# A change to a kernel

A Trainium2 kernel in Tile for eight cores. Each change is traced through the code before it is run; then its result is given, and at the end why.

## The inputs

From the reference program:

~~~python
kernel_name = 'mk_xattn_seq_d2_seqx_r4_8c29da'
~~~

The reference program's inputs, by name, type and shape, before any split over the cores:

~~~text
x: bfloat16 [2, 512, 320]
ctx_768: bfloat16 [2, 1024, 192]
L0_xattn_w_q: bfloat16 [320, 320]
L0_xattn_w_k: bfloat16 [192, 320]
L0_xattn_w_v: bfloat16 [192, 320]
L0_xattn_w_k_dis: bfloat16 [192, 320]
L0_xattn_w_v_dis: bfloat16 [192, 320]
L0_xattn_w_out: bfloat16 [320, 320]
L0_xattn_b_out: bfloat16 [320]
L1_xattn_Wq: bfloat16 [320, 320]
L1_xattn_Wk: bfloat16 [192, 320]
L1_xattn_Wv: bfloat16 [192, 320]
L1_xattn_Wo: bfloat16 [320, 320]
L1_xattn_bo: bfloat16 [320]
~~~

## The kernel

This version passes the check below. Lines that stand in the diff are not repeated here, as marked.

~~~python
import contextlib
import concourse.bass as bass
from concourse import mybir
from concourse.kernels.custom_comms.operand import get_peer_info
from concourse.libnrt import PhysicalAddress, logical_to_physical_core_id
BF = mybir.dt.bfloat16
F32 = mybir.dt.float32
ALU = mybir.AluOpType
ACT = mybir.ActivationFunctionType
# ... lines 10 to 17 stand in the diff
        "ctx_768": ("core_a", None, None),
    }
def kernel(tc, ins, outs):
    nc = tc.nc
    out = outs[0]
    x, ctx = ins["x"], ins["ctx_768"]
    ctx0 = ctx[0, :, :]
    with (
        tc.tile_pool(name="const", bufs=1) as cp,
        tc.tile_pool(name="work", bufs=1) as wp,
        tc.tile_pool(name="pt", bufs=14) as ptp,
        tc.manual_schedule(),
        contextlib.ExitStack() as stack,
        contextlib.ExitStack() as kv_done,
    ):
        x_sb = cp.tile([128, 320], BF, name="x_sb")
        tok = cp.tile([128, 192], BF, name="tok")
        wq0 = cp.tile([112, 3, 320], BF, name="wq0")
        wkd = cp.tile([96, 2, 320], BF, name="wkd")
        wk0 = cp.tile([96, 2, 320], BF, name="wk0")
        wvd = cp.tile([96, 2, 320], BF, name="wvd")
        wv0 = cp.tile([96, 2, 320], BF, name="wv0")
        wout = cp.tile([80, 4, 320], BF, name="wout")
        ctx_sb = cp.tile([128, 2, 192], BF, name="ctx_sb")
# ... lines 42 to 48 stand in the diff
        v_sl = [cp.tile([128, 2, 20, 17], BF, name=f"v{d}") for d in range(4)]
        every = cp.tile([128, 8, 320], BF, name="every")
        kbd = cp.tile([80, 4, 2, 48], BF, name="kbd")
        vbd = cp.tile([80, 4, 2, 48], BF, name="vbd")
        def rows(eng, t, w):
            eng.dma_start(out=t[:, 0:2, 0:320], in_=w[0:224, :].rearrange("(c p) e -> p c e", p=112))
            eng.dma_start(out=t[0:96, 2, 0:320], in_=w[224:320, :])
        def dcs(eng, t, w):
# ... lines 57 to 63 stand in the diff
        nc.vector.memset(tok[32:64, :], 0.0)
        nc.vector.memset(b0[:], 0.0)
        nc.scalar.preload_act_table_set("natural_log_exp_and_others")
        quarter = nc.scalar.partition_id() % 4
        nc.sync.dma_start(out=x_sb[:], in_=x[0, :, :])
        nc.gpsimd.dma_start(out=tok[0:32, :], in_=ctx0[0:32, :])
        nc.gpsimd.dma_start(out=tok[32:48, :], in_=ctx0[1008:1024, :])
# ... lines 71 to 76 stand in the diff
        dcs(nc.sync, wvd, ins["L0_xattn_w_v_dis"])
        dcs(nc.sync, wv0, ins["L0_xattn_w_v"])
        nc.sync.dma_start(out=wout[:], in_=ins["L0_xattn_w_out"][:, :].rearrange("(c p) e -> p c e", p=80))
        nc.scalar.dma_start(out=ctx_sb[:], in_=ctx0[bass.ds(quarter * 256, 256), :].rearrange("(p b) c -> p b c", b=2))
        nc.sync.dma_start(out=b0[0:1, :], in_=ins["L0_xattn_b_out"][:].unsqueeze(0))
        nc.sync.dma_start(out=b0[1:2, :], in_=ins["L1_xattn_bo"][:].unsqueeze(0))
        dcs(nc.sync, wk1, ins["L1_xattn_Wk"])
        dcs(nc.sync, wv1, ins["L1_xattn_Wv"])
        rows(nc.sync, wq1, ins["L1_xattn_Wq"])
        mq = cp.tile([128, 8], F32, name="mq")
        nc.gpsimd.memset(mq[:], 1.0)
        nc.gpsimd.affine_select(out=mq[:], in_=mq[:], compare_op=ALU.is_ge, fill=0.0, base=0,
# ... lines 89 to 95 stand in the diff
                                pattern=[[0, 1]], channel_multiplier=1)
        nc.gpsimd.affine_select(out=mpar[:, 0:1], in_=mpar[:, 0:1], compare_op=ALU.is_ge, fill=0.0, base=39,
                                pattern=[[0, 1]], channel_multiplier=-1)
        b16 = cp.tile([96, 6], BF, name="b16")
        nc.gpsimd.memset(b16[:], 2.0)
        nc.gpsimd.memset(b16[:, 2:3], 1.0)
        nc.gpsimd.memset(b16[:, 5:6], 1.0)
        nc.gpsimd.affine_select(out=b16[:], in_=b16[:], compare_op=ALU.is_ge, fill=0.0, base=0,
# ... lines 104 to 112 stand in the diff
        nc.vector.memset(wk1[:, :, 320:384], 0.0)
        nc.vector.memset(wq1[:, :, 320:384], 0.0)
        nc.vector.memset(v_sl[0][:, :, :, 16:17], 1.0)
        def open_exchange():
# ... lines 117 to 142 stand in the diff
            return psX.tile(shape, dt, name="m", tag="m")
        with tc.tile_pool(name="psF", bufs=2, space=PS) as psF, tc.tile_pool(name="psG", bufs=4, space=PS) as psG:
            def fbank(shape, dt=F32):
                return psF.tile(shape, dt, name="f", tag="f")
            def bank(shape, dt=F32):
                return psG.tile(shape, dt, name="g", tag="g")
            junk = mbank([128, 512])
            def warm(n, cols=512):
                for _ in range(n):
                    nc.tensor.matmul(junk[:, 0:cols], lhsT=zero[:, 0:128], rhs=zero[:, 0:cols], start=True, stop=True)
            warm(4)
            for j, (e0, n) in enumerate(EC):
# ... lines 155 to 179 stand in the diff
                    for i, m in enumerate(ms):
                        for c in range(2):
                            nc.tensor.matmul(ps[:, i, ts, :], lhsT=w[:, c, m * 80:(m + 1) * 80],
                                             rhs=tokT[:, c, ts, :], start=c == 0, stop=c == 1)
                return ps
            def spread(eng, bd, hf, ps):
                ms = slice(2 * hf, 2 * hf + 2)
                ps = ps[:].rearrange("p m s t -> p m (s t)")
                if eng is nc.scalar:
                    nc.scalar.copy(bd[0:40, ms, 0, :], ps[0:40])
                    nc.scalar.mul(bd[:, ms, 1, :], ps, mpar[:, 1:2])
# ... lines 191 to 280 stand in the diff
                logical_to_physical_core_id(root + r, arm.node_id_4, trn_type="TRN2"), node_id=arm.node_id_4)
        def send(cc, arm, r, dst, src, sem):
            peer = get_peer_info(arm.pa, pa_of(arm, r))
            cc.remote_dma(dst, src, remote_sem=sem, pid=peer.peer_pid, routing_id=peer.peer_routing_id,
                          dma_engine_mask=peer.peer_dma_mask)
        def arrivals(arm, src, dst):
            return bin(get_peer_info(pa_of(arm, src), pa_of(arm, dst)).peer_dma_mask).count("1")
        def exchange(i):
            sl = (k_sl, v_sl)[i]
            inc = set()
            for arm in tc.SwitchCoreId([ET.Pool], n=128):
                rank = arm.logical % 8
                for d in (1, 2, 3):
                    to = rank // 4 * 4 + (rank + d) % 4
                    send(kv, arm, to, sl[d][:], sl[0][:], kv.sems[3 * i + d - 1])
                    inc.add(arrivals(arm, rank, to))
            (inc,) = inc
# ... lines 298 to 314 stand in the diff
                    nc.tensor.matmul(ps[:], lhsT=ctxT[:, c, b * 128:(b + 1) * 128], rhs=wv1[:, c, :],
                                     start=c == 0, stop=c == 1)
                nc.vector.tensor_copy(v_sl[0][:, b, :, 0:16], ps[:].rearrange("p (h d) -> p h d", d=16))
            res = None
            def residual(part):
                nonlocal res
                if part == 0:
                    res = mbank([128, 320])
# ... lines 323 to 424 stand in the diff
        ):
            def tmp(shape, dt=F32):
                return psB.tile(shape, dt, name="b", tag="b")
            sc = tmp([128, 24, 16])
            for m in range(4):
                nc.tensor.matmul(sc[:, 6 * m:6 * m + 6, :], lhsT=qt[:, m, :], rhs=kbd[:, m, :, :], start=True, stop=True)
            m0 = sp.tile([128, 24], F32, name="m0")
            e0 = sp.tile([128, 24, 16], F32, name="e0")
            pq = sp.tile([128, 24, 16], BF, name="pq")
            gate = sp.tile([128, 8, 3], F32, name="gate")
            nc.vector.memset(gate[:], 0.5)
            nc.vector.memset(gate[:, :, 2:3], 1.0)
            nc.vector.reduce_max(m0[:], sc[:], axis=mybir.AxisListType.X)
            nc.vector.tensor_tensor(e0[:], sc[:], m0[:].unsqueeze(2).broadcast_to([128, 24, 16]), op=ALU.subtract)
            nc.scalar.activation(e0[:], e0[:], ACT.Exp, scale=float(40 ** -0.5))
            nc.vector.reduce_sum(m0[:], e0[:], axis=mybir.AxisListType.X)
            nc.vector.reciprocal(m0[:], m0[:])
            nc.vector.tensor_tensor(m0[:], m0[:], gate[:].rearrange("p h g -> p (h g)"), op=ALU.mult)
            nc.vector.tensor_tensor(pq[:], e0[:], m0[:].unsqueeze(2).broadcast_to([128, 24, 16]), op=ALU.mult)
            p0s = sp.tile([96, 4, 128], BF, name="p0s")
            for m in range(4):
                t = tmp([96, 128], BF)
                nc.tensor.transpose(t[:], pq[:, 6 * m:6 * m + 6, :].rearrange("p g t -> p (g t)"), ident[:])
                nc.vector.tensor_copy(p0s[:, m, :], t[:])
            x1s = sp.tile([112, 3, 128], BF, name="x1s")
            for j, (c0, n) in enumerate(EC):
                t = tmp([112, 128])
                nc.tensor.matmul(t[0:n, :], lhsT=x_sb[:, c0:c0 + n], rhs=ident[:], start=True, stop=False)
                nc.tensor.matmul(t[0:n, :], lhsT=b0[:, c0:c0 + n], rhs=sel0[:], start=False, stop=False)
                for m in range(4):
                    nc.tensor.matmul(t[0:n, :], lhsT=vw[:, m, c0:c0 + n], rhs=p0s[:, m, :], start=False, stop=m == 3)
                nc.vector.tensor_copy(x1s[0:n, j, :], t[0:n, :])
            qs = sp.tile([128, 8, 128], BF, name="qs")
# ... lines 458 to 466 stand in the diff
                    q = tmp([128, 128])
                    for j, (c0, n) in enumerate(EC):
                        nc.tensor.matmul(q[:], lhsT=wq1[0:n, j, h * 16:h * 16 + 128], rhs=x1s[0:n, j, :],
                                         start=j == 0, stop=j == 2)
                    nc.vector.tensor_tensor(qs[:], q[:].unsqueeze(1).broadcast_to([128, 8, 128]),
                                            mq[:].unsqueeze(2).broadcast_to([128, 8, 128]), op=ALU.mult)
                sc = psA.tile([128, 4, 256], F32, name="sc")
                for d in range(4):
                    nc.tensor.matmul(sc[:, d, :], lhsT=qs[:, h % 8, :], rhs=k_sl[d][:, h // 8, :], start=True, stop=True)
                nc.vector.reduce_max(top[:], sc[:].rearrange("p d k -> p (d k)"), axis=mybir.AxisListType.X)
                nc.vector.tensor_scalar(top[:], top[:], -0.25, None, op0=ALU.mult)
                nc.scalar.activation(pr[:].rearrange("p b k -> p (b k)"), sc[:].rearrange("p d k -> p (d k)"), ACT.Exp,
                                     scale=0.25, bias=top[:])
                t = tmp([128, 8, 128], BF)
                for b in range(8):
                    nc.tensor.transpose(t[:, b, :], pr[:, b, :], ident[:])
                nc.vector.tensor_copy(prT[:], t[:])
                for b in range(8):
                    nc.tensor.matmul(o[:, h, :], lhsT=prT[:, b, :], rhs=v_sl[b // 2][:, b % 2, h, :],
# ... lines 486 to 513 stand in the diff
~~~

## The check

Each version is built for the chip and then run in the instruction-level simulator with its race detector on. The run must end, and the outputs must be finite and agree with the reference within bounds. A version can fail by a data race, a semaphore race, a deadlock, NaN or inf, wrong values, a read of memory that it has not written, or a refusal by the build. The simulator fills memory that was never written with NaN and refuses most reads of bytes that still belong to an earlier tile. Tile gives a tile its slot at its first write; tiles of one tag take their slots in the order in which the code first writes them, while other ready work may be reordered; a deadlock over slots is found when the kernel is built.

## Change 1, to the kernel above

~~~diff
--- before.py
+++ after.py
@@ -10,8 +10,8 @@
 ET = mybir.EngineType
 PS = bass.MemoryType.PSUM
 EC = [(0, 112), (112, 112), (224, 96)]
-SHIFT = 32.0
-LOW, HIGH = 1e-18, 1e25
+SHIFT = 48.0
+LOW, HIGH = 1e-33, 1e29
 def input_shard_spec():
     return {
         "x": ("core_a", ("core_b", "hbm"), None),
@@ -42,7 +42,7 @@
         wk1 = cp.tile([96, 2, 384], BF, name="wk1")
         wq1 = cp.tile([112, 3, 384], BF, name="wq1")
         wv1 = cp.tile([96, 2, 320], BF, name="wv1")
-        wo = cp.tile([128, 3, 320], BF, name="wo")
+        wo = cp.tile([128, 2, 2, 320], BF, name="wo")
         b0 = cp.tile([128, 320], BF, name="b0")
         sel0 = cp.tile([128, 128], BF, name="sel0")
         k_sl = [cp.tile([128, 3, 256], BF, name=f"k{d}") for d in range(4)]
@@ -57,7 +57,6 @@
             eng.dma_start(out=t[:, :, 0:320], in_=w[:, :].rearrange("(c p) e -> p c e", p=96))
         zero = cp.tile([128, 512], BF, name="zero")
         ones = cp.tile([128, 128], BF, name="ones")
-        ot = cp.tile([128, 3, 128], BF, name="ot")
         ident = cp.tile([128, 128], BF, name="ident")
         nc.vector.memset(zero[:], 0.0)
         nc.vector.memset(tok[64:128, :], 0.0)
@@ -71,6 +70,7 @@
         nc.gpsimd.memset(ident[:], 1.0)
         nc.gpsimd.affine_select(out=ident[:], in_=ident[:], compare_op=ALU.is_equal, fill=0.0, base=0,
                                 pattern=[[-1, 128]], channel_multiplier=1)
+        nc.gpsimd.memset(ctx_sb[0:1, 0, 0:1], 0.0)
         rows(nc.sync, wq0, ins["L0_xattn_w_q"])
         dcs(nc.sync, wkd, ins["L0_xattn_w_k_dis"])
         dcs(nc.sync, wk0, ins["L0_xattn_w_k"])
@@ -89,7 +89,7 @@
                                 pattern=[[-16, 8]], channel_multiplier=1)
         nc.gpsimd.affine_select(out=mq[:], in_=mq[:], compare_op=ALU.is_ge, fill=0.0, base=15,
                                 pattern=[[16, 8]], channel_multiplier=-1)
-        mqw = cp.tile([128, 8, 128], BF, name="mqw")
+        mqw = cp.tile([128, 8, 64], BF, name="mqw")
         mpar = cp.tile([80, 2], F32, name="mpar")
         nc.gpsimd.memset(mpar[:], 1.0)
         nc.gpsimd.affine_select(out=mpar[:, 1:2], in_=mpar[:, 1:2], compare_op=ALU.is_ge, fill=0.0, base=-40,
@@ -104,9 +104,10 @@
                                 pattern=[[-16, 6]], channel_multiplier=1)
         nc.gpsimd.affine_select(out=b16[:], in_=b16[:], compare_op=ALU.is_ge, fill=0.0, base=15,
                                 pattern=[[16, 6]], channel_multiplier=-1)
-        nc.vector.memset(vbd[:, 2:4, :, :], 0.0)
-        nc.vector.memset(ot[64:128, 0, :], 0.0)
-        nc.vector.memset(wo[64:128, 0, :], 0.0)
+        eps = cp.tile([128, 10, 33], BF, name="eps")
+        nc.vector.memset(eps[:], 0.0)
+        nc.vector.memset(eps[0:1, :, 16:17], 1e-36)
+        nc.vector.memset(wo[:, 1, :, :], 0.0)
         nc.vector.memset(ones[:], 1.0)
         nc.vector.memset(sel0[:], 0.0)
         nc.vector.memset(sel0[0:1, :], 1.0)
@@ -117,26 +118,31 @@
             nonlocal kv
             nc.gpsimd.memset(every[:].rearrange("p r e -> p (r e)").bitcast(F32), 0.0)
             kv = kv_done.enter_context(tc.collective(
-                replica_groups=[list(range(8))], sems=7,
+                replica_groups=[list(range(8))], sems=8,
                 shared_outs=[t[:] for d in (1, 2, 3) for t in (k_sl[d], v_sl[d])] + [every[:]]))
-            w1o = ins["L1_xattn_Wo"]
-            nc.gpsimd.dma_start(out=wo[0:64, 0, :], in_=w1o[0:64, :])
-            nc.gpsimd.dma_start(out=wo[:, 1:3, :], in_=w1o[64:320, :].rearrange("(c p) e -> p c e", p=128))
+            w1o = ins["L1_xattn_Wo"][:, :].rearrange("(r s d) e -> s r d e", s=2, d=16)
+            for par in range(2):
+                nc.gpsimd.dma_start(out=wo[:, 0, par, :], in_=w1o[par, 0:8])
+                nc.gpsimd.dma_start(out=wo[96:128, 1, par, :], in_=w1o[par, 8:10])
         kv = None
         xt = wp.tile([112, 3, 128], BF, name="xt")
         tokT = wp.tile([96, 2, 3, 16], BF, name="tokT")
         qt = wp.tile([80, 4, 128], BF, name="qt")
         e0t = wp.tile([96, 4, 128], BF, name="e0t")
-        r0 = wp.tile([128, 4, 6], BF, name="r0")
-        r16 = wp.tile([128, 4, 6, 16], BF, name="r16")
+        r0 = wp.tile([64, 2, 4, 6], BF, name="r0")
+        r16 = wp.tile([64, 2, 4, 6, 16], BF, name="r16")
         p0 = wp.tile([96, 4, 128], BF, name="p0")
         vw = wp.tile([96, 4, 320], BF, name="vw")
         ctxT = wp.tile([96, 2, 256], BF, name="ctxT")
         x1t = wp.tile([112, 3, 128], BF, name="x1t")
-        qbd = wp.tile([128, 5, 4, 128], BF, name="qbd")
-        def q1_mm(ps, m):
+        qbd = wp.tile([128, 5, 2, 256], BF, name="qbd")
+        q1s = wp.tile([128, 2, 3, 64], BF, name="q1s")
+        tot = wp.tile([128, 4], BF, name="tot")
+        def half(f):
+            return slice(64 * f, 64 * f + 64)
+        def q1_mm(ps, m, f):
             for j, (e0, n) in enumerate(EC):
-                nc.tensor.matmul(ps, lhsT=wq1[0:n, j, m * 128:(m + 1) * 128], rhs=x1t[0:n, j, :],
+                nc.tensor.matmul(ps, lhsT=wq1[0:n, j, m * 128:(m + 1) * 128], rhs=x1t[0:n, j, half(f)],
                                  start=j == 0, stop=j == 2)
         psX = stack.enter_context(tc.tile_pool(name="psX", bufs=2, space=PS))
         def mbank(shape, dt=F32):
@@ -155,25 +161,20 @@
                 xps = bank([112, 128], BF)
                 nc.tensor.transpose(xps[0:n, :], x_sb[:, e0:e0 + n], ident[:])
                 (nc.vector.tensor_copy if j == 1 else nc.scalar.copy)(xt[0:n, j, :], xps[0:n, :])
-            nc.scalar.copy(mqw[:], mq[:].unsqueeze(2).broadcast_to([128, 8, 128]))
+            nc.scalar.copy(mqw[:], mq[:].unsqueeze(2).broadcast_to([128, 8, 64]))
             open_exchange()
             warm(2, 128)
-            qps = [fbank([80, 2, 128]) for _ in range(2)]
-            def q0_mm(j, ms):
+            qps = [None, None]
+            def q0_mm(f, j):
                 n = EC[j][1]
-                for m in ms:
-                    nc.tensor.matmul(qps[m // 2][:, m % 2, :], lhsT=wq0[0:n, j, m * 80:(m + 1) * 80], rhs=xt[0:n, j, :],
-                                     start=j == 0 and m % 2 == 0, stop=j == 2 and m % 2 == 1, skip_group_check=True)
-            q0_mm(0, range(4))
-            q0_mm(1, range(4))
-            tps = bank([96, 2, 128], BF)
-            for c in range(2):
-                nc.tensor.transpose(tps[:, c, :], tok[:, c * 96:(c + 1) * 96], ident[:])
-            nc.vector.tensor_copy(tokT[:], tps[:, :, 0:48].rearrange("p c (s t) -> p c s t", t=16))
-            q0_mm(2, range(4))
-            nc.scalar.copy(qt[:, 0:2, :], qps[0][:])
-            nc.vector.tensor_copy(qt[:, 2:4, :], qps[1][:])
-            del qps
+                if j == 0:
+                    qps[f] = fbank([80, 4, 64])
+                for m in range(4):
+                    nc.tensor.matmul(qps[f][:, m, :], lhsT=wq0[0:n, j, m * 80:(m + 1) * 80], rhs=xt[0:n, j, half(f)],
+                                     start=j == 0 and m == 0, stop=j == 2 and m == 3, skip_group_check=True)
+                if j == 2:
+                    nc.scalar.copy(qt[:, :, half(f)], qps[f][:])
+                    qps[f] = None
             def tok_proj(wdis, wan, ms):
                 ps = bank([80, 2, 3, 16])
                 for w, ts in ((wdis, slice(0, 3, 2)), (wan, slice(1, 2))):
@@ -191,90 +192,131 @@
                 else:
                     eng.tensor_tensor(bd[:, ms, :, :], ps.unsqueeze(2).broadcast_to([80, 2, 2, 48]),
                                       mpar[:].unsqueeze(1).unsqueeze(3).broadcast_to([80, 2, 2, 48]), op=ALU.mult)
+            def s0_part(f, ms, bank=bank):
+                s = bank([96, len(ms), 64])
+                for i, m in enumerate(ms):
+                    nc.tensor.matmul(s[:, i, :], lhsT=kbd[:, m, :, :], rhs=qt[:, m, half(f)], start=True, stop=True)
+                nc.scalar.activation(e0t[:, ms[0]:ms[-1] + 1, half(f)], s[:], ACT.Exp, scale=float(40 ** -0.5))
+            def l_part(f, ms):
+                l = bank([64, len(ms), 6])
+                for i, m in enumerate(ms):
+                    nc.tensor.matmul(l[:, i, :], lhsT=e0t[:, m, half(f)], rhs=b16[:], start=True, stop=True)
+                sl = slice(ms[0], ms[-1] + 1)
+                with nc.allow_low_precision("bf16 softmax normaliser"):
+                    nc.vector.reciprocal(r0[:, f, sl, :], l[:])
+                return lambda: nc.vector.tensor_copy(
+                    r16[:, f, sl, :, :], r0[:, f, sl, :].unsqueeze(3).broadcast_to([64, len(ms), 6, 16]))
+            def rb_part(f, ms, bank):
+                rb = bank([96, len(ms), 64])
+                for i, m in enumerate(ms):
+                    nc.tensor.matmul(rb[:, i, :], lhsT=r16[:, f, m, :, :], rhs=ident[0:64, 0:64], start=True, stop=True)
+                sl = slice(ms[0], ms[-1] + 1)
+                nc.vector.tensor_tensor(p0[:, sl, half(f)], e0t[:, sl, half(f)], rb[:], op=ALU.mult)
+            def k1_chunk(m, bank, eng):
+                ps = bank([128, 256])
+                for c in range(2):
+                    nc.tensor.matmul(ps[:], lhsT=wk1[:, c, m * 128:(m + 1) * 128], rhs=ctxT[:, c, :],
+                                     start=c == 0, stop=c == 1)
+                (eng.copy if eng is nc.scalar else eng.tensor_copy)(k_sl[0][:, m, :], ps[:])
+            def vw_block(m):
+                ps = bank([96, 320])
+                nc.tensor.matmul(ps[:], lhsT=vbd[:, m, :, :], rhs=wout[:, m, :], start=True, stop=True)
+                nc.scalar.copy(vw[:, m, :], ps[:])
+            def x1_mm(ps, f, lhs, rhs, first=False, last=False):
+                for j in (0, 2, 1):
+                    e0, n = EC[j]
+                    nc.tensor.matmul(ps[j][0:n], lhsT=lhs(e0, n), rhs=rhs[:, half(f)], skip_group_check=True,
+                                     start=first and j != 2, stop=last and j != 0)
+            def x1_begin(ps, f):
+                x1_mm(ps, f, lambda e0, n: x_sb[:, e0:e0 + n], ident, first=True)
+                x1_mm(ps, f, lambda e0, n: b0[:, e0:e0 + n], sel0)
+            def x1_add(ps, f, m):
+                x1_mm(ps, f, lambda e0, n: vw[:, m, e0:e0 + n], p0[:, m, :], last=m == 3)
+            q0_mm(0, 0)
+            q0_mm(0, 1)
+            tps = bank([96, 2, 128], BF)
+            for c in range(2):
+                nc.tensor.transpose(tps[:, c, :], tok[:, c * 96:(c + 1) * 96], ident[:])
+            nc.vector.tensor_copy(tokT[:], tps[:, :, 0:48].rearrange("p c (s t) -> p c s t", t=16))
+            q0_mm(0, 2)
+            q0_mm(1, 0)
             spread(nc.vector, kbd, 0, tok_proj(wkd, wk0, (0, 1)))
             spread(nc.vector, kbd, 1, tok_proj(wkd, wk0, (2, 3)))
+            q0_mm(1, 1)
+            s0_part(0, (0, 1))
+            spread(nc.vector, vbd, 0, tok_proj(wvd, wv0, (0, 1)))
+            s0_part(0, (2, 3))
+            q0_mm(1, 2)
+            vps = tok_proj(wvd, wv0, (2, 3))
+            r16_0 = l_part(0, (0, 1))
+            vw_block(0)
+            spread(nc.vector, vbd, 1, vps)
+            del vps
+            r16_0()
+            vw_block(1)
+            r16_1 = l_part(0, (2, 3))
+            r16_1()
             cps = mbank([96, 2, 2, 128], BF)
             for c in range(2):
                 for b in range(2):
                     nc.tensor.transpose(cps[:, c, b, :], ctx_sb[:, b, c * 96:(c + 1) * 96], ident[:])
+            vw_block(2)
+            rb_part(0, (0, 1), bank)
+            xa = [fbank([112, 2, 64]), fbank([112, 64])]
+            xa = [xa[0][:, 0, :], xa[1][:], xa[0][:, 1, :]]
+            x1_begin(xa, 0)
+            vw_block(3)
+            rb_part(0, (2, 3), mbank)
             nc.vector.tensor_copy(ctxT[:], cps[:].rearrange("p c b k -> p c (b k)"))
             del cps
-            def s0_half(hf):
-                s = fbank([96, 2, 128])
-                for i in range(2):
-                    m = 2 * hf + i
-                    nc.tensor.matmul(s[:, i, :], lhsT=kbd[:, m, :, :], rhs=qt[:, m, :], start=True, stop=True)
-                nc.scalar.activation(e0t[:, 2 * hf:2 * hf + 2, :], s[:], ACT.Exp, scale=float(40 ** -0.5))
-            s0_half(0)
-            spread(nc.vector, vbd, 0, tok_proj(wvd, wv0, (0, 1)))
-            s0_half(1)
-            vps = tok_proj(wvd, wv0, (2, 3))
-            def k1_chunks(ms, bank=bank):
-                ps = bank([128, len(ms), 256])
-                for i, m in enumerate(ms):
-                    for c in range(2):
-                        nc.tensor.matmul(ps[:, i, :], lhsT=wk1[:, c, m * 128:(m + 1) * 128], rhs=ctxT[:, c, :],
-                                         start=c == 0, stop=c == 1)
-                return lambda: nc.scalar.copy(k_sl[0][:, ms[0]:ms[0] + len(ms), :], ps[:])
-            def vw_block(m):
-                ps = bank([96, 320])
-                nc.tensor.matmul(ps[:], lhsT=vbd[:, m, :, :], rhs=wout[:, m, :], start=True, stop=True)
-                nc.scalar.copy(vw[:, m, :], ps[:])
-            def l_half(hf):
-                l = bank([128, 2, 6])
-                for i in range(2):
-                    nc.tensor.matmul(l[:, i, :], lhsT=e0t[:, 2 * hf + i, :], rhs=b16[:], start=True, stop=True)
-                with nc.allow_low_precision("bf16 softmax normaliser"):
-                    nc.vector.reciprocal(r0[:, 2 * hf:2 * hf + 2, :], l[:])
-                nc.vector.tensor_copy(r16[:, 2 * hf:2 * hf + 2, :, :],
-                                      r0[:, 2 * hf:2 * hf + 2, :].unsqueeze(3).broadcast_to([128, 2, 6, 16]))
-            def x1_mm(lhs, rhs, first=False, last=False):
-                for j in (0, 2, 1):
-                    e0, n = EC[j]
-                    nc.tensor.matmul(x1ps[1][:] if j == 1 else x1ps[0][0:n, j // 2, :], lhsT=lhs(e0, n), rhs=rhs,
-                                     start=first and j != 2, stop=last and j != 0, skip_group_check=True)
-            def rb_half(hf, bank=bank):
-                rb = bank([96, 2, 128])
-                for i in range(2):
-                    nc.tensor.matmul(rb[:, i, :], lhsT=r16[:, 2 * hf + i, :, :], rhs=ident[:], start=True, stop=True)
-                nc.vector.tensor_tensor(p0[:, 2 * hf:2 * hf + 2, :], e0t[:, 2 * hf:2 * hf + 2, :], rb[:], op=ALU.mult)
-            l_half(0)
-            spread(nc.scalar, vbd, 1, vps)
-            vw_block(0)
-            l_half(1)
-            vw_block(1)
-            x1ps = [fbank([112, 2, 128]), fbank([112, 128])]
-            x1_mm(lambda e0, n: x_sb[:, e0:e0 + n], ident[:], first=True)
-            x1_mm(lambda e0, n: b0[:, e0:e0 + n], sel0[:])
-            rb_half(0)
-            vw_block(2)
-            rb_half(1, mbank)
-            vw_block(3)
-            k1_chunks((0,), mbank)()
+            s0_part(1, range(4))
             for m in range(4):
-                x1_mm(lambda e0, n: vw[:, m, e0:e0 + n], p0[:, m, :], last=m == 3)
-            nc.vector.tensor_copy(x1t[:, 0, :], x1ps[0][:, 0, :])
-            nc.scalar.copy(x1t[:, 1, :], x1ps[1][:])
-            nc.vector.tensor_copy(x1t[0:96, 2, :], x1ps[0][0:96, 1, :])
-            k1_chunks((1,), bank)()
-            k1_chunks((2,), bank)()
-            q1 = [mbank([128, 128]), bank([128, 128]), mbank([128, 2, 128])]
-            q1_mm(q1[0][:], 0)
-            q1_mm(q1[1][:], 0)
-            nc.scalar.mul(qbd[:, 0, 3, :], q1[1][:], mq[:, 3:4])
+                x1_add(xa, 0, m)
+            nc.vector.tensor_copy(x1t[:, 0, 0:64], xa[0])
+            nc.scalar.copy(x1t[:, 1, 0:64], xa[1])
+            nc.vector.tensor_copy(x1t[0:96, 2, 0:64], xa[2][0:96])
+            k1_chunk(0, mbank, nc.scalar)
+            k1_chunk(1, bank, nc.scalar)
+            def spread_q(g, f):
+                hh = g % 2 * 4
+                nc.vector.tensor_tensor(qbd[:, g, f, :].rearrange("p (h q) -> p h q", h=4),
+                                        q1s[:, f, g // 2, :].unsqueeze(1).broadcast_to([128, 4, 64]),
+                                        mqw[:, hh:hh + 4, :], op=ALU.mult)
+            qa = [mbank([128, 64]), bank([128, 64]), mbank([128, 2, 64])]
+            q1_mm(qa[0][:], 0, 0)
+            q1_mm(qa[1][:], 0, 0)
             for m in (1, 2):
-                q1_mm(q1[2][:, m - 1, :], m)
-            nc.vector.tensor_tensor(qbd[:, 0, 0:3, :], q1[0][:].unsqueeze(1).broadcast_to([128, 3, 128]),
-                                    mq[:, 0:3].unsqueeze(2).broadcast_to([128, 3, 128]), op=ALU.mult)
-            def spread_q(g):
-                hh = g % 2 * 4
-                nc.vector.tensor_tensor(qbd[:, g, :, :], q1s[:, g // 2, :].unsqueeze(1).broadcast_to([128, 4, 128]),
-                                        mqw[:, hh:hh + 4, :], op=ALU.mult)
-            q1s = wp.tile([128, 3, 128], BF, name="q1s")
-            nc.vector.tensor_copy(q1s[:, 0, :], q1[0][:])
-            spread_q(1)
-            nc.scalar.copy(q1s[:, 1:3, :], q1[2][:])
-            spread_q(2)
+                q1_mm(qa[2][:, m - 1, :], m, 0)
+            nc.scalar.mul(qbd[:, 0, 0, 192:256], qa[1][:], mq[:, 3:4])
+            nc.vector.tensor_tensor(qbd[:, 0, 0, 0:192].rearrange("p (h q) -> p h q", h=3),
+                                    qa[0][:].unsqueeze(1).broadcast_to([128, 3, 64]),
+                                    mq[:, 0:3].unsqueeze(2).broadcast_to([128, 3, 64]), op=ALU.mult)
+            nc.vector.tensor_copy(q1s[:, 0, 0, :], qa[0][:])
+            nc.vector.tensor_copy(q1s[:, 0, 1:3, :], qa[2][:])
+            del qa
+            spread_q(1, 0)
+            spread_q(2, 0)
+            k1_chunk(2, bank, nc.scalar)
+            l_part(1, range(4))()
+            spread_q(3, 0)
+            spread_q(4, 0)
+            rb_part(1, range(4), bank)
+            xb = bank([112, 3, 64])
+            def x1_mm(ps, f, lhs, rhs, first=False, last=False):
+                for j, (e0, n) in enumerate(EC):
+                    nc.tensor.matmul(ps[0:n, j, :], lhsT=lhs(e0, n), rhs=rhs[:, half(f)], skip_group_check=True,
+                                     start=first and j == 0, stop=last and j == 2)
+            x1_begin(xb, 1)
+            for m in range(4):
+                x1_add(xb, 1, m)
+            nc.vector.tensor_copy(x1t[:, 0:2, 64:128], xb[:, 0:2, :])
+            nc.vector.tensor_copy(x1t[0:96, 2, 64:128], xb[0:96, 2, :])
+            del xb
+        def second_queries():
+            qb = mbank([128, 3, 64])
+            for m in range(3):
+                q1_mm(qb[:, m, :], m, 1)
+            nc.vector.tensor_copy(q1s[:, 1, :, :], qb[:])
         def pa_of(arm, r):
             root = arm.logical - arm.logical % 8
             return PhysicalAddress.from_phys(
@@ -298,17 +340,23 @@
             for d in (1, 2, 3):
                 kv.wait_inc(kv.sems[3 * i + d - 1], inc, acquire=[sl[d][:]])
         exchange(0)
-        tot = wp.tile([128, 2], BF, name="tot")
-        flag = wp.tile([1, 1], mybir.dt.int32, name="flag")
-        def count_safe(c, recip, n):
-            safe = wp.tile([128, n], F32, name=f"safe{c}")
+        flag = wp.tile([1, 2], mybir.dt.int32, name="flag")
+        def count_safe(c, recip, p, n):
+            safe = wp.tile([p, n], F32, name=f"safe{c}")
             nc.vector.tensor_scalar(safe[:], recip, LOW, None, op0=ALU.is_ge)
             with nc.allow_low_precision("a count up to 24"):
                 nc.vector.scalar_tensor_tensor(out=safe[:], in0=recip, scalar=HIGH, in1=safe[:], op0=ALU.is_le,
-                                               op1=ALU.mult, accum_out=tot[:, c:c + 1])
+                                               op1=ALU.mult, accum_out=tot[0:p, c:c + 1])
+        def raise_flag(i, place, cols):
+            for k, c in enumerate(cols):
+                nc.tensor.matmul(place, lhsT=tot[:, c:c + 1], rhs=ones[:, 0:1], start=k == 0, stop=c == cols[-1])
+            nc.vector.tensor_scalar(flag[:, i:i + 1], place, len(cols) // 2 * (24 * 64 + 10 * 128) - 0.5, None,
+                                    op0=ALU.is_lt)
+        mine = wp.tile([128, 320], BF, name="mine")
         with tc.tile_pool(name="psS", bufs=2, space=PS, reuse_waits="tile") as psS:
-            x1h = wp.tile([128, 320], BF, name="x1h")
-            x1l = wp.tile([128, 320], BF, name="x1l")
+            x1r = wp.tile([128, 320], F32, name="x1r")
+            x1h = wp.tile([128, 160], BF, name="x1h")
+            x1l = wp.tile([128, 160], BF, name="x1l")
             def v1_block(b):
                 ps = mbank([128, 320])
                 for c in range(2):
@@ -323,102 +371,127 @@
                 lhs, rhs = ([(ident[:], x_sb[:]), (ones[:], b0[:])] + [(p0[:, m, :], vw[:, m, :]) for m in range(4)])[part]
                 nc.tensor.matmul(res[:], lhsT=lhs, rhs=rhs, start=part == 0, stop=part == 5)
                 if part == 5:
-                    nc.vector.tensor_copy(x1h[:], res[:])
-                    nc.vector.tensor_tensor(x1l[:], res[:], x1h[:], op=ALU.subtract)
+                    nc.vector.tensor_copy(x1r[:], res[:])
+                    nc.vector.tensor_copy(x1h[:], x1r[:, 160:320])
+                    nc.vector.tensor_tensor(x1l[:], x1r[:, 160:320], x1h[:], op=ALU.subtract)
                     res = None
+            def count_l0():
+                nc.vector.memset(tot[64:128, 0:2], 0.0)
+                for f in range(2):
+                    count_safe(f, r0[:, f, :, :].rearrange("p m g -> p (m g)"), 64, 24)
             side = [
-                [lambda: spread_q(3), lambda: spread_q(4)],
+                [second_queries],
+                [lambda g=g: spread_q(g, 1) for g in range(5)],
                 [lambda: v1_block(0)],
                 [lambda: v1_block(1), lambda: exchange(1)],
-                [],
             ] + [[lambda part=part: residual(part)] for part in range(6)]
-            side[3].append(lambda: count_safe(0, r0[:].rearrange("p m g -> p (m g)"), 24))
-            units = ([(g, d, b) for d in (0, 1) for g in range(5) for b in range(2)] +
-                     [(g, d, b) for g in range(5) for d in (2, 3) for b in range(2)])
-            o_bf = wp.tile([128, 20, 16], BF, name="o_bf")
-            rl = wp.tile([128, 20], F32, name="rl")
-            och = [(0, 64), (64, 128), (192, 128)]
+            side[5].append(count_l0)
+            units = ([(f, g, 0) for f in range(2) for g in range(5)] + [(0, g, 1) for g in range(5)] +
+                     [(0, g, d) for g in range(5) for d in (2, 3)] + [(1, g, d) for g in range(5) for d in (1, 2, 3)])
+            sizes = [1, 2, 2, 2, 3] + [3] * 9 + [2, 1]
+            rl = [wp.tile([128, 10], F32, name=f"rl{f}") for f in range(2)]
+            o_bf = [wp.tile([128, 10, 16], BF, name=f"o_bf{f}") for f in range(2)]
+            ot = [wp.tile([128, 2, 128], BF, name=f"ot{f}") for f in range(2)]
             o = None
             post = []
-            def flip(ch):
-                c0, n = och[ch]
-                t = mbank([128, 128], BF)
-                nc.tensor.transpose(t[0:n, :], o_bf[:].rearrange("p h d -> p (h d)")[:, c0:c0 + n], ident[:])
-                nc.vector.tensor_copy(ot[0:n, ch, :], t[0:n, :])
-            def finish_group(g):
-                hs = slice(4 * g, 4 * g + 4)
-                nc.vector.reciprocal(rl[:, hs], o[:, hs, 16])
-                nc.vector.tensor_tensor(o_bf[:, hs, :], o[:, hs, 0:16],
-                                        rl[:, hs].unsqueeze(2).broadcast_to([128, 4, 16]), op=ALU.mult)
-                if g in (0, 2):
-                    post.append(g // 2)
+            def flip(f, ch, t):
+                nc.tensor.matmul(t, lhsT=o_bf[f][:].rearrange("p r d -> p (r d)")[:, 32 * ch:32 * ch + 128],
+                                 rhs=ident[:], start=True, stop=True)
+                nc.vector.tensor_copy(ot[f][:, ch, :], t)
+            def project(f, ch, place, cols, first=False):
+                for par in range(2):
+                    nc.tensor.matmul(place, lhsT=ot[f][:, ch, half(par)], rhs=wo[:, ch, par, cols],
+                                     start=first and par == 0, stop=ch == 1 and par == 1)
+            def finish_first():
+                fin = mbank([128, 512])
+                raise_flag(0, fin[0:1, 400:401], (0, 2))
+                for ch in range(2):
+                    project(0, ch, fin[0:64, 0:320], slice(0, 320), first=ch == 0)
+                nc.vector.tensor_tensor(mine[0:64, :], fin[0:64, 0:320], x1r[0:64, :], op=ALU.add)
+            def finish_group(f, g):
+                rs = slice(2 * g, 2 * g + 2)
+                nc.vector.reciprocal(rl[f][:, rs], o[:, rs, 16])
+                for par in range(2):
+                    nc.vector.tensor_tensor(o_bf[f][half(par), rs, :], o[half(par), rs, 17 * par:17 * par + 16],
+                                            rl[f][half(par), rs].unsqueeze(2).broadcast_to([64, 2, 16]), op=ALU.mult)
+            pend, late = [[], []], []
             def pv(limit):
                 nonlocal o
-                for _ in range(min(limit, len(pend))):
+                f = 0 if 0 in left else 1
+                for _ in range(min(limit, len(pend[f]))):
                     if o is None:
-                        o = mbank([128, 20, 17])
-                    g, d, b, p = pend.pop(0)
-                    for j in range(4):
-                        nc.tensor.matmul(o[:, 4 * g + j, :], lhsT=p[:, j, :], rhs=v_sl[d][:, b, 4 * g + j, :],
-                                         start=(g, d, b, j) == (0, 0, 0, 0), stop=(d, b, j) == (3, 1, 3),
-                                         skip_group_check=True)
-                    if (d, b) == (3, 1):
-                        finish_group(g)
+                        o = mbank([128, 10, 33])
+                        nc.tensor.matmul(o[:], lhsT=sel0[:], rhs=eps[:], start=True, stop=False, skip_group_check=True)
+                    g, d, p = pend[f].pop(0)
+                    for b in range(2):
+                        for r in range(2):
+                            nc.tensor.matmul(
+                                o[:, 2 * g + r, :], lhsT=p[:, b, 128 * r:128 * r + 128],
+                                rhs=v_sl[d][:, b, :, :].rearrange("p h u -> p (h u)")[:, 34 * (2 * g + r):34 * (2 * g + r) + 33],
+                                start=False, stop=(d, b, r) == (3, 1, 1), skip_group_check=True)
+                    left.remove(f)
+                    if d == 3:
+                        finish_group(f, g)
+                        if (f, g) == (0, 4):
+                            o = None
+                            count_safe(2, rl[0][:], 128, 10)
+                            for ch in range(2):
+                                post.append(lambda ch=ch: flip(0, ch, mbank([128, 128])[:]))
+                            post.append(finish_first)
+                        if (f, g) == (1, 3):
+                            post.append(lambda: flip(1, 0, mbank([128, 128])[:]))
                         break
-            sizes = [2] + [3] * 12 + [2]
-            pend, late = [], []
+            left = [f for f, _, _ in units]
             pos = 0
             for t, n in enumerate(sizes):
                 us = units[pos:pos + n]
                 pos += n
-                s = psS.tile([128, 3, 4, 128], F32, name="s", tag="s")
-                for i, (g, d, b) in enumerate(us):
-                    nc.tensor.matmul(s[:, i, :, :], lhsT=k_sl[d][:, g // 2, b * 128:(b + 1) * 128],
-                                     rhs=qbd[:, g, :, :], start=True, stop=True)
-                p = ptp.tile([128, 3, 4, 128], BF, name="p")
-                nc.scalar.activation(p[:, 0:n, :, :], s[:, 0:n, :, :], ACT.Exp, scale=0.25, bias=-SHIFT)
-                while post:
-                    flip(post.pop(0))
+                s = psS.tile([128, 3, 2, 256], F32, name="s", tag="s")
+                for i, (f, g, d) in enumerate(us):
+                    for b in range(2):
+                        nc.tensor.matmul(s[:, i, b, :], lhsT=k_sl[d][:, g // 2, b * 128:(b + 1) * 128],
+                                         rhs=qbd[:, g, f, :], start=True, stop=True)
+                p = ptp.tile([128, 3, 2, 256], BF, name="p")
+                nc.scalar.activation(p[:, 0:n], s[:, 0:n], ACT.Exp, scale=0.25, bias=-SHIFT)
+                if post:
+                    post.pop(0)()
                 if t > 3:
-                    pv(3 if t < 10 else 6)
+                    pv(4 if t < 10 else 6)
                 for f in side[t] if t < len(side) else ():
                     f()
-                pend.extend(late)
-                late = [(g, d, b, p[:, i, :, :]) for i, (g, d, b) in enumerate(us)]
+                for f, *u in late:
+                    pend[f].append(u)
+                late = [(f, g, d, p[:, i, :, :]) for i, (f, g, d) in enumerate(us)]
             fin = [mbank([128, 160]), psS.tile([128, 3, 512], F32, name="fin", tag="s")]
-            fin_out = [fin[0][:], fin[1][:, 0, 0:160]]
-            def fin_mm(i, lhs, w, first=False, last=False):
-                nc.tensor.matmul(fin_out[i], lhsT=lhs, rhs=w[:, 160 * i:160 * i + 160], start=first, stop=last)
-            def fin_begin(i):
-                fin_mm(i, ident[:], x1h, first=True)
-                fin_mm(i, ident[:], x1l)
-                for ch in range(2):
-                    fin_mm(i, ot[:, ch, :], wo[:, ch, :])
-            pv(6)
-            fin_begin(0)
-            pend.extend(late)
-            pv(6)
-            fin_begin(1)
-            while pend:
+            fin_out = [fin[0][64:128, :], fin[1][64:128, 0, 0:160]]
+            while pend[1]:
                 pv(6)
-            nc.tensor.matmul(fin[1][:, 1, 0:128], lhsT=o_bf[:, 12:20, :], rhs=ident[:], start=True, stop=True)
-            count_safe(1, rl[:], 20)
-            nc.vector.tensor_copy(ot[:, 2, :], fin[1][:, 1, 0:128])
+            while post:
+                post.pop(0)()
+            project(1, 0, fin_out[0], slice(0, 160), first=True)
+            for f, *u in late:
+                pend[f].append(u)
+            while pend[1]:
+                pv(6)
+            for w, first in ((x1h, True), (x1l, False)):
+                nc.tensor.matmul(fin_out[1], lhsT=ident[:, 64:128], rhs=w[:], start=first, stop=False)
+            project(1, 0, fin_out[1], slice(160, 320))
+            t = fin[1][:, 1, 0:128]
+            nc.tensor.matmul(t, lhsT=o_bf[1][:].rearrange("p r d -> p (r d)")[:, 32:160], rhs=ident[:], start=True, stop=True)
+            count_safe(3, rl[1][:], 128, 10)
+            nc.vector.tensor_copy(ot[1][:, 1, :], t)
             total = psS.tile([128, 3, 512], F32, name="total", tag="s")
-            for c in range(2):
-                nc.tensor.matmul(total[0:1, 0, 0:1], lhsT=tot[:, c:c + 1], rhs=ones[:, 0:1], start=c == 0, stop=c == 1)
-            nc.vector.tensor_scalar(flag[:], total[0:1, 0, 0:1], 44 * 128 - 0.5, None, op0=ALU.is_lt)
+            raise_flag(1, total[0:1, 0, 0:1], (0, 1, 2, 3))
             for i in range(2):
-                fin_mm(i, ot[:, 2, :], wo[:, 2, :], last=True)
-            mine = wp.tile([128, 320], BF, name="mine")
-            nc.vector.tensor_copy(mine[:, 0:160], fin_out[0])
-            nc.scalar.copy(mine[:, 160:320], fin_out[1])
+                project(1, 1, fin_out[i], slice(160 * i, 160 * i + 160))
+            nc.vector.tensor_tensor(mine[64:128, 0:160], fin_out[0], x1r[64:128, 0:160], op=ALU.add)
+            nc.scalar.copy(mine[64:128, 160:320], fin_out[1])
         fixed = wp.tile([128, 320], BF, name="fixed")
-        def flag_on(*engines):
-            return nc.values_load(flag[:], engines=engines, min_val=0, max_val=1,
+        def flag_on(i, *engines):
+            return nc.values_load(flag[:, i:i + 1], engines=engines, min_val=0, max_val=1,
                                   skip_runtime_bounds_check_because="it is the result of a comparison")
         with (
-            tc.If(flag_on(ET.PE, ET.Activation, ET.DVE) != 0),
+            tc.If(flag_on(1, ET.PE, ET.Activation, ET.DVE) != 0),
             tc.tile_pool(name="safe", bufs=1) as sp,
             tc.tile_pool(name="psA", bufs=1, space=PS) as psA,
             tc.tile_pool(name="psB", bufs=2, space=PS) as psB,
@@ -458,9 +531,8 @@
             pr = sp.tile([128, 8, 128], BF, name="pr")
             prT = sp.tile([128, 8, 128], BF, name="prT")
             top = sp.tile([128, 1], F32, name="top")
-            os = sp.tile([128, 20, 16], BF, name="os")
-            ots = sp.tile([128, 3, 128], BF, name="ots")
-            nc.vector.memset(ots[64:128, 0, :], 0.0)
+            os = sp.tile([128, 2, 10, 16], BF, name="os")
+            ots = sp.tile([128, 2, 2, 128], BF, name="ots")
             o = psA.tile([128, 20, 17], F32, name="o")
             for h in range(20):
                 if h % 8 == 0:
@@ -486,28 +558,34 @@
                                      start=h == 0 and b == 0, stop=b == 7, skip_group_check=True)
             rs = sp.tile([128, 20], F32, name="rs")
             nc.vector.reciprocal(rs[:], o[:, :, 16])
-            nc.vector.tensor_tensor(os[:], o[:, :, 0:16], rs[:].unsqueeze(2).broadcast_to([128, 20, 16]), op=ALU.mult)
-            for ch, (c0, n) in enumerate(och):
-                t = tmp([128, 128], BF)
-                nc.tensor.transpose(t[0:n, :], os[:].rearrange("p h d -> p (h d)")[:, c0:c0 + n], ident[:])
-                nc.vector.tensor_copy(ots[0:n, ch, :], t[0:n, :])
+            for par in range(2):
+                nc.vector.tensor_tensor(os[:, par], o[:, par:20:2, 0:16], rs[:, par:20:2].unsqueeze(2).broadcast_to([128, 10, 16]),
+                                        op=ALU.mult)
+                for ch in range(2):
+                    t = tmp([128, 128], BF)
+                    nc.tensor.transpose(t[:], os[:, par].rearrange("p r d -> p (r d)")[:, 32 * ch:32 * ch + 128], ident[:])
+                    nc.vector.tensor_copy(ots[:, ch, par, :], t[:])
             y = tmp([128, 320])
             nc.tensor.matmul(y[:], lhsT=ident[:], rhs=x_sb[:], start=True, stop=False)
             nc.tensor.matmul(y[:], lhsT=ones[:], rhs=b0[:], start=False, stop=False)
             for m in range(4):
                 nc.tensor.matmul(y[:], lhsT=p0s[:, m, :], rhs=vw[:, m, :], start=False, stop=False)
-            for ch in range(3):
-                nc.tensor.matmul(y[:], lhsT=ots[:, ch, :], rhs=wo[:, ch, :], start=False, stop=ch == 2)
+            for ch in range(2):
+                for par in range(2):
+                    nc.tensor.matmul(y[:], lhsT=ots[:, ch, par, :], rhs=wo[:, ch, par, :], start=False, stop=ch + par == 2)
             nc.vector.tensor_copy(fixed[:], y[:])
         out_v = out.rearrange("b (r p) e -> p (b r) e", p=128)
-        for arm in tc.SwitchCoreId([ET.Pool], n=128):
-            rank = arm.logical % 8
-            with tc.If(flag_on(ET.Pool) != 0):
-                nc.gpsimd.tensor_copy(mine[:], fixed[:])
-            if rank == 0:
-                kv.wait_inc(kv.sems[6], sum(arrivals(arm, r, 0) for r in range(1, 8)), acquire=[every[:]])
-            else:
-                send(kv, arm, 0, every[:, rank, :], mine[:], kv.sems[6])
+        for f in range(2):
+            for arm in tc.SwitchCoreId([ET.Pool], n=128):
+                rank = arm.logical % 8
+                with tc.If(flag_on(f, ET.Pool) != 0):
+                    nc.gpsimd.tensor_copy(mine[half(f), :], fixed[half(f), :])
+                if rank == 0:
+                    kv.wait_inc(kv.sems[6 + f], sum(arrivals(arm, r, 0) for r in range(1, 8)), acquire=[every[half(f), :, :]])
+                else:
+                    send(kv, arm, 0, every[half(f), rank, :], mine[half(f), :], kv.sems[6 + f])
+            nc.sync.dma_start(out=out_v[half(f), 0, :], in_=mine[half(f), :])
+            if f == 0:
+                nc.sync.dma_start(out=out_v[half(f), 1:8, :], in_=every[half(f), 1:8, :])
         kv_done.close()
-        nc.sync.dma_start(out=out_v[:, 0, :], in_=mine[:])
-        nc.scalar.dma_start(out=out_v[:, 1:8, :], in_=every[:, 1:8, :])
+        nc.scalar.dma_start(out=out_v[64:128, 1:8, :], in_=every[64:128, 1:8, :])
~~~

### Trace

1. Hunks in order.
- `SHIFT`, `LOW`, `HIGH` change.
- `wo` becomes [128,2,2,320]; the old `ot` goes; `ctx_sb` gets a one-element memset.
- `mqw` is 64 wide; `eps` is added; three memsets go.
- `sems=8`; `Wo` is loaded per head parity.
- Layer 0, x1 and q1 run in query halves `f`; `r0`, `r16`, `qbd`, `q1s` and `tot` change shape.
- The attention loop uses units (f,g,d), sizes of 16 trips and an `o` of [128,10,33].
- The count has four columns and the flag two.
- The recovery branch uses parity layout; the output goes in two halves on `sems[6+f]`.

2. PSUM space. psX 2, psF 2, psG 4 make 8 banks. Later psS has two tiles of 3·2·256·4 = 6144 B, three banks each, so 6+2 = 8. `o` is 330·4 = 1320 B and fits one bank; `fin` [128,512] is exactly one bank.

3. Start flags in q0. `start=j == 0 and m == 0` clears the bank once. M is 80 for every m, so the same three quadrants are covered, and m=1..3 find clear bits and overwrite. j=1,2 accumulate. The Trainium skill's PSUM page gives this as a working idiom: `first_mm` on the first matmul, disjoint columns after it.

4. x1, first half. `for j in (0, 2, 1)`: j=0 starts bank `xa[0]` over 112 partitions, j=2 writes 96 partitions of the same bank at other columns without start, j=1 starts its own bank. Does the later `def x1_mm` alter the first half? `x1_add(xa, 0, m)` runs before the rebinding; `x1_begin(xb, 1)` runs after it, with j=0 first in the shared bank. Both callers see the form that matches their `ps`.

5. Layer-0 softmax. `l_part` writes [64,len,6] into `r0[:, f, sl, :]`. `rb_part` multiplies `r16[:, f, m]` (64×96) by `ident[0:64,0:64]` into [96,64]. `p0` gets both halves of all four m before `residual`. The removed `vbd[:, 2:4]` memset served the scalar branch of `spread`, which wrote only 40 rows of parity 0; now `spread(nc.vector, vbd, 1, vps)` writes all 80, so no NaN remains.

6. Slots before the loop. `cps` holds one m slot while `rb_part(0, (2, 3), mbank)` takes junk's. The `ctxT` copy frees `cps` before `k1_chunk(0, mbank, ...)`; then `qa[0]` and `qa[2]` take slots freed by the `ctxT` copy and the k copy. In psF, both `qps` are copied before `xa`. In psG, `vps` is the only tile held across others, beside l and vw tiles: three of four. Its DVE reader follows only a reciprocal that needs an earlier PE matmul. No cycle.

7. Units: 10+5+10+15 = 40; sizes 10+27+3 = 40. t0 has (0,0,0); t2 ends f=0, d=0; t3 begins f=1. `qbd[:, g, 1]` is written at side[1], after `second_queries` in side[0] wrote `q1s[:,1]`; t3 reads it later. `v1_block` runs at t2 and t3, and PV starts at t4.

8. PV by hand. At t4 `pend[0]` holds five units, four are done; t5 does one; t6 none; t7 does three with d=1; t8 three; t9 finishes g=0 and breaks; t10 g=1, t11 g=2, t12 g=3, t13 g=4. `o=None` then, and post gets two flips and `finish_first`. t14: first flip, then a new `o` and six f=1 units. t15: second flip, two units ending g=0. After the loop g=1,2,3 finish and (4,1),(4,2) drain; `late` holds (1,4,3). `left` has no 0 then, so `f` is 1. The names `f` rebound by `for f in side[t]` do no harm, since `late` carries its own tuple.

9. Could m slots deadlock? `o` and `res` fill both from t4 to t9; no other mbank tile is written until t14. Then `o` of f=1 keeps one slot and flip 1, `finish_first`'s fin, flip(1,0) and `fin[0]` take the other in turn. `fin[0]` is created earlier but first written by `project(1, 0, fin_out[0], ...)`, after those. Each earlier holder is read by DVE without waiting on later PE work. Closed. `fin[1]` and `total` use the two s slots after the last Exp.

10. P tiles: 16 against 14 slots. t14 and t15 need two; t0 and t1 were consumed at t4.

11. The 33-column trick. Column 34(2g+r) starts head 4g+2r; columns 0–15 are its values, 16 its ones, 17–32 the next head's. lhsT columns 128r.. hold those two heads times 64 queries. `17 * par` picks the right block and column 16 is the denominator for both. `eps` at column 16 enters through `sel0` with start=True, so every later write accumulates; 1e-36 is a normal bf16. `v_sl[0]`'s ones are memset and travel with the exchange.

12. Output projection. `flip` ch 1 takes columns 32..159, so pairs 8 and 9 land on rows 96..127, where `wo[96:128, 1]` is loaded; rows 0..95 are zeroed by the memset. lhsT is [128,64] and the f=1 output starts at partition 64, a legal column tile. `fin_out[1]` includes x1h+x1l for columns 160..319; `fin_out[0]` adds `x1r[64:128,0:160]`. All bytes agree, and each DVE add has one PSUM input.

13. Wo DMA: out `wo[:, 0, par, :]` is [128,320], in `w1o[par, 0:8]` is [8,16,320]. Counts match (40960 elements), the SBUF side keeps partitions in dim 0, and order (r,d) matches. Whether the builder insists on equal shapes is not shown; this stays a risk.

14. Counts. Columns 0,1: 64·24 each with rows 64..127 zeroed by `count_l0`; columns 2,3: 128·10. Flag 0: 2816−0.5; flag 1: 5632−0.5. Any shortfall in (0,2) also lowers the four-column sum, so flag 0 implies flag 1 and `fixed` is written before Pool copies it. With exp(s−48) the reciprocals sit near 1e18, inside 1e-33..1e29, for moderate scores.

15. `raise_flag(0, fin[0:1, 400:401], ...)` shares its bank with the projections. The later start clears bits, not data, and Tile serialises the DVE read against PE on one bank.

16. Output. Each half has its own semaphore, so no wait mixes increments. The early SP read of `every[half(0), 1:8]` follows the acquire of the same rows; half 1's remote writes touch other partitions. On other ranks nobody writes `every`, and the memset fills it. `mine[0:64]` and `mine[64:128]` are all written. `collective`'s internals are not printed.

17. Recovery branch: `par:20:2` gives ten heads, `ch + par == 2` stops last, `ots` is written whole. Consistent.

18. Weighing: no certain fault is found. The riskiest new access is the read of `every` before `kv_done.close()`, closed by `acquire=[every[half(f), :, :]]`; the remaining doubt is the shape of the Wo DMA, a build refusal if any. The forecast is a pass.

Verdict before the run: it passes the check (chance of passing: 75 in 100).

### Result

The version passed the check.

## Why change 1 passed

A near version read memory that it had not written, or went out of bounds:

~~~text
concourse.bass_interp.WorkerFailure: Worker process crashed during simulation: 1 (exit code 1), 2 (exit code 1), 3 (exit code 1), 4 (exit code 1), 5 (exit code 1), 6 (exit code 1), 7 (exit code 1), 8 (exit code 1)
Worker 1 raised RuntimeError: Attempt to read data for sbuf tensor ot1_850 (id: 63) accessed memory that's uninitialized
(The other workers' errors are in this exception's `raised`, and on stderr.)
~~~

From that version to this one:

~~~diff
--- before.py
+++ after.py
@@ -465,7 +465,8 @@
             fin = [mbank([128, 160]), psS.tile([128, 3, 512], F32, name="fin", tag="s")]
             fin_out = [fin[0][64:128, :], fin[1][64:128, 0, 0:160]]
+            while pend[1]:
+                pv(6)
             while post:
                 post.pop(0)()
-            pv(6)
             project(1, 0, fin_out[0], slice(0, 160), first=True)
             for f, *u in late:
~~~

It could most easily break at `project(1, 0, fin_out[0], ...)`, which reads `ot[1][:, 0]`. Only `flip(1, 0, ...)` writes those bytes, and it is put on `post` when unit (1,3) with d=3 has run.

At the loop's end `post` holds only `finish_first`. `pend[1]` holds eleven units: g=1, 2 and 3 with d=1 to 3, then (4,1) and (4,2). `pv` breaks after each finished group. So `while pend[1]: pv(6)` finishes g=1, 2 and 3, appends the flip and drains the last two units. The `while post` loop after it then runs `finish_first` and the flip, and the projection reads written bytes.

The near version emptied `post` first and then called one `pv(6)`, which stops after three units, at the end of g=1. The flip was not yet on `post` when `project` read the tile, and nothing popped it afterwards. The message fits: `ot1_850` is the tile named `ot1`, which is `ot[1]`, and the read is of uninitialized memory. The message does not name the reading instruction; `project(1, 0, ...)` is the likely one.

The rule comes from the code: Python order decides whether the write is ever emitted, and here the check refuses the projection's read of unwritten bytes.

On a chip. No chip run of this version is shown, and a pass in the simulator leaves that open.

The trace in hindsight. The forecast was right. Step 8 decided it: its recount holds (six units at t14, two at t15, then "g=1,2,3 finish and (4,1),(4,2) drain"), and step 9 puts flip(1,0) before the projection into `fin[0]`. Neither states that `ot[1]` is unwritten until `post` is emptied after that drain, and step 18 ranks the read of `every` as riskiest instead. The pass settles step 13's doubt: the build takes the Wo DMA. Step 13 rested on unseen builder behaviour, step 16 on the unprinted collective, and step 14 on scores being moderate. No second fault was named.

To carry over. When writes are deferred through a work list, count which entries have been appended when the list is emptied, with the break and limit of the loop that appends them, before trusting the first read of what they write.
